# A change to a kernel

A Trainium2 kernel in raw Bass. Each change is traced through the code before it is run; then its result is given, and at the end why.

## The inputs

From the reference program:

~~~python
kernel_name = 'mk_rec_standalone_d1_rec_r8_ae1014'
_drawn_inputs = setup_inputs
def setup_inputs(seed: int=0):
    np.random.seed(seed)
    _w = jnp.asarray
    def _rec_inputs():
        import jax
        import jax.numpy as jnp
        _rk = jax.random.key(seed)
        r_x0 = -0.000520686 + 1.00062 * jax.random.normal(jax.random.fold_in(_rk, 1), (2048, 32, 32), jnp.float32)
        return r_x0
    r_x0 = _rec_inputs()
    def _L0_rec_setup():
        import jax, jax.numpy as jnp
        import numpy as np
        B, M, D = (256, 32, 32)
        H1, H2 = (128, 64)
        def _cin_layer(x0, x, kernel):
            m = x0.shape[1]
            h_prev = x.shape[1]
            W = kernel.reshape(m, h_prev, kernel.shape[1])
            return jnp.einsum('bmd,bhd,mho->bod', x0, x, W)
        key = jax.random.key(seed)
        ks = jax.random.split(key, 5)
        x0 = jax.random.normal(ks[0], (B, M, D), dtype=jnp.float32)
        k1 = jax.random.normal(ks[1], (M * M, M), dtype=jnp.float32) * 0.05
        k2 = jax.random.normal(ks[2], (M * M, H1), dtype=jnp.float32) * 0.05
        k3 = jax.random.normal(ks[3], (M * H1, H2), dtype=jnp.float32) * 0.05
        kf = jax.random.normal(ks[4], (M + H1 + H2, 1), dtype=jnp.float32) * 0.05
        return {'x0': x0, 'k1': k1, 'k2': k2, 'k3': k3, 'kf': kf}
    _L0_rec_all = _L0_rec_setup()
    _L0_rec_in = {k: v for k, v in _L0_rec_all.items() if k in ('k1', 'k2', 'k3', 'kf')}
    del _L0_rec_all
    return {'r_x0': r_x0, 'L0_rec_k1': _L0_rec_in['k1'], 'L0_rec_k2': _L0_rec_in['k2'], 'L0_rec_k3': _L0_rec_in['k3'], 'L0_rec_kf': _L0_rec_in['kf']}
def setup_inputs(seed=0):
    import zlib
    import numpy as np
    out = dict(_drawn_inputs(seed))
    spreads = {}
    factors = {}
    for name, (base, spread) in spreads.items():
        noise = np.random.default_rng([zlib.crc32(name.encode()), seed]).standard_normal(out[name].shape)
        drawn = base * np.exp(spread * noise) if base else spread * noise
        out[name] = jnp.asarray(drawn.astype(out[name].dtype))
    for name, factor in factors.items():
        out[name] = (out[name] * factor).astype(out[name].dtype)
    return out
~~~

## The kernel

This version passes the check below.

~~~python
from contextlib import ExitStack
import numpy as np
import concourse.bass as bass
from concourse import mybir
F32 = mybir.dt.float32
BF16 = mybir.dt.bfloat16
ALU = mybir.AluOpType
ACT = mybir.ActivationFunctionType
AX = mybir.AxisListType
B, M, D = 2048, 32, 32
H1, H2 = 128, 64
G = M
Q = 4
P = Q * M
CHUNK = 512
CHUNKS = 4
SLAB = CHUNKS * CHUNK
SLABS = B * D // SLAB
PAIR = SLAB // 2
BCH = CHUNK // D
WRAP = 2 * M - 1
NBUF = 4
PARTS = 3
K3_PARTS = 2
ZERO, A, B_, C = (0, 0), (9, 2), (6, 6), (7, 8)
UV, UW, VW, WW = range(4)
TILES = 4
FIRST = {UV: (ZERO, A), UW: (ZERO, B_), VW: (A, C), WW: (B_, C)}
SECOND = {UW: (ZERO, C), VW: (A, B_)}
HALFWAY = slice((Q - 1) * M, P)
ORDERS = (FIRST, {t: pair[::-1] for t, pair in FIRST.items()})
FEATS = slice(0, (Q - 1) * M)
KZ, KF2, KF1, PICK, FOLD = (slice(*ends) for ends in (
    (0, 4 * M), (4 * M, 4 * M + 1), (4 * M + 1, 4 * M + 2), (4 * M + 2, 8 * M + 2), (8 * M + 2, 9 * M + 2)))
def index(pair, q, i):
    return tuple((i + first + step * q) % M for first, step in pair)
def rows_of_tables():
    orders = [[index(FIRST[t], q, i) for q in range(Q) for i in range(M)] for t in range(TILES)]
    rows = [[a * M + c for a, c in o] for o in orders] + [[c * M + a for a, c in o] for o in orders]
    return np.array(rows + [[(p % M) * (M + 1) for p in range(P)]])
def selections():
    pick = np.zeros((M, Q, M), np.float32)
    fold = np.zeros((Q, M, M), np.float32)
    home, fix = {}, np.zeros((P, 2, 2, P), np.float32)
    for q in range(Q):
        for i in range(M):
            for m in index((B_, C), q, i):
                pick[m, q, i] += 1
                fold[q, i, m] -= 1
            for n, t in enumerate((UV, WW)):
                home[frozenset(index(FIRST[t], q, i))] = (n, q * M + i)
    for source, t in enumerate((UW, VW)):
        for q in range(Q):
            for i in range(M):
                n, row = home[frozenset(index(SECOND[t], q, i))]
                fix[q * M + i, n, source, row] += (1, 0.5)[n]
    return (np.tile(pick.reshape(M, P), (CHUNKS, 1)),
            fix.reshape(P, 4 * P), fold.reshape(P, M))
def small(kf, pick, fold):
    kz = np.zeros((P, FOLD.stop), np.float32)
    kz[0:H2, M] = kz[H2:, M + 1] = kf[M + H1:, 0]
    kz[:, 2 * M:KZ.stop] = np.tile(np.eye(M, dtype=np.float32), (Q, 2))
    kz[:, KF2] = kf[M:M + H1]
    kz[:, KF1] = np.tile(kf[0:M], (Q, 1))
    kz[:, PICK] = pick
    kz[:, FOLD] = fold
    return kz
def wait(engine, semaphore, value):
    if not isinstance(value, int) or value > 0:
        engine.wait_ge(semaphore, value)
def cin_kernel(nc, u_rows, v_rows, x_chunks, k1g, k2t, k3p, kz, fixes, out):
    with ExitStack() as ctx:
        def sb(name, shape, dt=F32):
            return ctx.enter_context(nc.sbuf_tensor(name, shape, dt))
        def pb(name, shape):
            return ctx.enter_context(nc.psum_tensor(name, shape, F32))
        def sem(name):
            return ctx.enter_context(nc.semaphore(name))
        us = [sb(f"u_{n}", [P, SLAB]) for n in range(NBUF)]
        vs = [sb(f"v_{n}", [P, SLAB]) for n in range(NBUF)]
        xc = [sb(f"xc_{n}", [P, CHUNK]) for n in range(NBUF)]
        split = [sb(f"split_{p}", [P, PARTS, CHUNK], BF16) for p in range(2)]
        low = [sb(f"low_{p}", [P, CHUNK]) for p in range(2)]
        feat = [sb(f"feat_{p}", [P, SLAB]) for p in range(2)]
        prod = [sb(f"prod_{p}", [P, TILES, SLAB]) for p in range(2)]
        xsb = [sb(f"xsb_{p}", [P, CHUNK]) for p in range(2)]
        xy = [sb(f"xy_{p}", [P, CHUNK]) for p in range(2)]
        k3s = us[NBUF - 1][:].rearrange("p (k h) -> p k h", h=H1)
        k2s = vs[NBUF - 1][:, 0:M * G]
        kzs = sb("kzs", [P, FOLD.stop])
        tt = prod[1][:, UW:, :].rearrange("p t n -> p (t n)")[:, 0:(M + WRAP) * 2 * M]
        t_places = tt.rearrange("p (c a) -> p c a", a=2 * M)
        vts = sb("vts", [P, H1])
        idle = sb("idle", [P, CHUNK], BF16)
        vk = sb("vk", [H1, 2 * M])
        k1s = sb("k1s", [P, 2 * TILES + 1, G])
        w = sb("w", [P, TILES, 2 * G])
        wf = sb("wf", [P, G])
        kf1 = kzs[:, KF1]
        picks = sb("picks", [P, P], BF16)
        fixs = sb("fixs", [P, 4 * P])
        ones = sb("ones", [P, CHUNKS])
        sums = sb("sums", [P, SLABS * BCH])
        result = sb("result", [CHUNKS, SLABS * BCH])
        acc = [[pb(f"acc_{p}_{h}", [P, CHUNK]) for h in range(2)] for p in range(2)]
        rot = pb("rot", [P, SLAB])
        vt_ps, v_ps, t_ps = acc[0][1][:, 0:H1], acc[1][1][:, 0:WRAP], acc[0][0]
        sum_ps = acc[1][1][:, P:2 * P].rearrange("p (t g) -> p t g", g=G)
        fixes_ps = acc[1][0][:, P:P + 4 * G].rearrange("p (n g) -> p n g", g=2 * G)
        fold_ps = [acc[1][0][0:M, 2 * G:3 * G], acc[1][1][2 * M:3 * M, 2 * G:3 * G]]
        rest_ps = acc[1][1][2 * M:, 2 * G:3 * G]
        k2_in, kz_in, k3_in = sem("k2_in"), sem("kz_in"), [sem(f"k3_in{n}") for n in range(K3_PARTS)]
        fix_in, k1_in = sem("fix_in"), sem("k1_in")
        first_in = [[sem(f"first_in{s}{half}") for half in range(2)] for s in range(2)]
        uv_in = [sem(f"uv_in{n}") for n in range(NBUF)]
        xc_in = [sem(f"xc_in{n}") for n in range(NBUF)]
        stored = sem("stored")
        idle_ready, ones_ready = sem("idle_ready"), sem("ones_ready")
        tt_cleared, wf_cleared = sem("tt_cleared"), sem("wf_cleared")
        vt_ready, vts_ready, v_done, v_ready = (sem(n) for n in ("vt_ready", "vts_ready", "v_done", "v_ready"))
        t_ready, tt_ready, sum_ready = sem("t_ready"), [sem(f"tt_ready{n}") for n in range(2)], sem("sum_ready")
        w_ready = [sem(f"w_ready{h}") for h in range(2)]
        fix_ready, fixed = sem("fix_ready"), sem("fixed")
        fold_ready = [sem(f"fold_ready{h}") for h in range(2)]
        wf_ready = [sem(f"wf_ready{h}") for h in range(2)]
        picks_ready = sem("picks_ready")
        high_ready, mid_ready = sem("high_ready"), sem("mid_ready")
        low_ready, split_ready = sem("low_ready"), sem("split_ready")
        first_split = sem("first_split")
        rot_ready = sem("rot_ready")
        uv_ready = sem("uv_ready")
        squares_ready = sem("squares_ready")
        products_ready = sem("products_ready")
        feat_ready = sem("feat_ready")
        first_feat = sem("first_feat")
        taken = sem("taken")
        acc_ready = sem("acc_ready")
        x1_ready = sem("x1_ready")
        x1_copied = sem("x1_copied")
        xy_ready = sem("xy_ready")
        sums_ready = sem("sums_ready")
        logits_ready, result_ready = sem("logits_ready"), [sem(f"result_ready{n}") for n in range(2)]
        block = ctx.enter_context(nc.Block())
        def rows_of(x, s, rows, columns, first=0, width=None):
            return bass.AP(tensor=x.tensor, offset=s * (P * columns) + first,
                           ap=[[columns, rows], [1, width or columns]])
        def diagonal(pair, q, turn):
            (c, dc), (a, da) = pair
            at = ((0 if turn else M) + c + dc * q) * 2 * M + a + da * q
            return tt[:, at:at + (M - 1) * (2 * M + 1) + 1:2 * M + 1]
        def place_t(copy, tiles, ready):
            for j in tiles:
                copy(t_places[quad(j), M + j:2 * M:Q, :], t_ps[quad(j), :].rearrange("p (c a) -> p c a", a=2 * M)
                     ).then_inc(ready, 1)
        def await_read(engine, it, n):
            if n % 2:
                engine.wait_ge(taken, 2 * it + (n + 1) // 2)
            else:
                wait(engine, acc_ready, NBUF * it + n)
        def pair(n):
            return slice(n * PAIR, (n + 1) * PAIR)
        def chunk(c):
            return slice(c * CHUNK, (c + 1) * CHUNK)
        def quad(c):
            return slice(c * M, (c + 1) * M)
        K3_COUNT = M // 2 // K3_PARTS
        LOGIT_PARTS = [(0, SLABS - 1), (SLABS - 1, SLABS)]
        @block.sync
        def _(sp):
            def load_xc(s, n):
                sp.dma_start(xc[n][:], rows_of(x_chunks, s, P, CHUNK)).then_inc(xc_in[n], 16)
            def load(s, n):
                sp.dma_start(us[n][:], rows_of(u_rows, s, P, SLAB)).then_inc(uv_in[n], 16)
                sp.dma_start(vs[n][:], rows_of(v_rows, s, P, SLAB)).then_inc(uv_in[n], 16)
            def load_halves(s, half):
                for r, x in ((us, u_rows), (vs, v_rows)):
                    sp.dma_start(r[s][:, pair(half)], rows_of(x, s, P, SLAB, half * PAIR, PAIR)
                                 ).then_inc(first_in[s][half], 16)
            for n in range(K3_PARTS):
                ks = slice(n * K3_COUNT, (n + 1) * K3_COUNT)
                sp.dma_start(k3s[:, ks, :], k3p[:, ks, :]).then_inc(k3_in[n], 16)
            load_xc(0, 0)
            sp.dma_start(k2s, k2t).then_inc(k2_in, 16)
            sp.dma_start(k1s[:], k1g).then_inc(k1_in, 16)
            load_halves(0, 1)
            sp.dma_start(fixs[:], fixes).then_inc(fix_in, 16)
            load_xc(1, 1)
            load_halves(0, 0)
            load_xc(2, 2)
            load_halves(1, 1)
            load_halves(1, 0)
            load_xc(3, 3)
            load(2, 2)
            sp.wait_ge(t_ready, 1)
            load(3, 3)
            def fetch(s, n):
                if isinstance(s, int) and s == NBUF:
                    sp.wait_ge(first_split, 1)
                else:
                    sp.wait_ge(split_ready, s - NBUF)
                load_xc(s, n)
                read = 4 * (s - NBUF + 1)
                sp.wait_ge(uv_ready, read)
                sp.wait_ge(products_ready, read)
                if isinstance(s, int) and s == NBUF:
                    sp.wait_ge(first_feat, 2)
                else:
                    sp.wait_ge(feat_ready, s - NBUF)
                load(s, n)
            for n in range(NBUF):
                fetch(NBUF + n, n)
            with sp.Fori(2, SLABS // NBUF) as it:
                for n in range(NBUF):
                    fetch(NBUF * it + n, n)
            for n, (s0, s1) in enumerate(LOGIT_PARTS):
                sp.wait_ge(result_ready[n], 1)
                sp.dma_start(bass.AP(tensor=out.tensor, offset=s0 * CHUNKS * BCH,
                                     ap=[[BCH, CHUNKS], [CHUNKS * BCH, s1 - s0], [1, BCH]]),
                             result[:, s0 * BCH:s1 * BCH].rearrange("c (s n) -> c s n", n=BCH)).then_inc(stored, 16)
            sp.wait_ge(stored, 32)
        @block.scalar
        def _(act):
            def square_w(s, p, n):
                nc.scalar.activation(prod[p][:, WW, pair(n)], rot[:, pair(n)], ACT.Square).then_inc(squares_ready, 1)
            def square_fields(s, p, n):
                wait(act, acc_ready, s - 1)
                nc.scalar.activation(feat[p][FEATS, :], us[n][FEATS, :], ACT.Square)
            def copy_fields(p, n):
                nc.scalar.copy(feat[p][quad(3), :], us[n][quad(3), :]).then_inc(feat_ready, 1)
            def square_half(half):
                act.wait_ge(first_in[0][half], 32)
                nc.scalar.activation(feat[0][FEATS, pair(half)], us[0][FEATS, pair(half)], ACT.Square)
            def copy_half(half):
                nc.scalar.copy(feat[0][quad(3), pair(half)], us[0][quad(3), pair(half)]).then_inc(first_feat, 1)
            def split_high(s, p, n):
                wait(act, rot_ready, s - 1)
                nc.scalar.activation(split[p][:, 0, :], xc[n][:], ACT.Copy).then_inc(high_ready, 1)
            def split_mid(s, p):
                act.wait_ge(low_ready, s + 1)
                nc.scalar.activation(split[p][:, 1, :], low[p][:], ACT.Copy).then_inc(mid_ready, 1)
            def take_x1(s, p):
                act.wait_ge(x1_ready, s + 1)
                wait(act, xy_ready, s - 1)
                nc.scalar.copy(xsb[p][:], acc[p][0][:]).then_inc(x1_copied, 1)
            act.dma_start(kzs[:], kz).then_inc(kz_in, 16)
            act.wait_ge(xc_in[0], 16)
            split_high(0, 0, 0)
            split_mid(0, 0)
            act.wait_ge(t_ready, 1)
            act.wait_ge(tt_cleared, 1)
            place_t(nc.scalar.copy, range(1, Q), tt_ready[1])
            act.wait_ge(rot_ready, 1)
            square_w(0, 0, 0)
            act.wait_ge(xc_in[1], 16)
            split_high(1, 1, 1)
            act.wait_ge(sum_ready, 1)
            nc.scalar.copy(w[:, :, G:2 * G], sum_ps).then_inc(w_ready[1], 1)
            act.wait_ge(products_ready, 2)
            square_w(0, 0, 1)
            split_mid(1, 1)
            square_half(1)
            copy_half(1)
            act.wait_ge(xc_in[2], 16)
            split_high(2, 0, 2)
            square_half(0)
            act.wait_ge(rot_ready, 2)
            square_w(1, 1, 0)
            split_mid(2, 0)
            copy_half(0)
            act.wait_ge(products_ready, 6)
            square_w(1, 1, 1)
            for half in range(2):
                act.wait_ge(first_in[1][half], 32)
            square_fields(1, 1, 1)
            def step(it, n):
                s = NBUF * it + n
                p, q = n % 2, (n + 1) % 2
                take_x1(s - 1, q)
                if not isinstance(s, int) or s + 1 < SLABS:
                    act.wait_ge(rot_ready, s + 2)
                    await_read(act, it, n)
                    square_w(s + 1, q, 0)
                    m, turn = (n + 1) % NBUF, it + (n + 1) // NBUF
                    wait(act, uv_in[m], 32 * turn + (32 if m > 1 else 0))
                    if not isinstance(s, int) or s < SLABS - 2:
                        after = (n + 2) % NBUF
                        act.wait_ge(xc_in[after], 16 * (it + (n + 2) // NBUF + 1))
                        split_high(s + 2, p, after)
                    if isinstance(s, int) and s == 1:
                        copy_fields(1, 1)
                        split_mid(3, 1)
                    square_fields(s + 1, q, m)
                    if n % 2 == 0:
                        copy_fields(q, m)
                    act.wait_ge(products_ready, 4 * (s + 1) + 2)
                    square_w(s + 1, q, 1)
                    if not isinstance(s, int) or 1 < s < SLABS - 2:
                        split_mid(s + 2, p)
                    if n % 2:
                        copy_fields(q, m)
            for n in range(1, NBUF):
                step(0, n)
            with act.Fori(1, SLABS // NBUF - 1) as it:
                for n in range(NBUF):
                    step(it, n)
            for n in range(NBUF):
                step(SLABS // NBUF - 1, n)
            take_x1(SLABS - 1, (SLABS - 1) % 2)
            s0, s1 = LOGIT_PARTS[0]
            act.wait_ge(logits_ready, 1)
            nc.scalar.copy(result[:, s0 * BCH:s1 * BCH], rot[0:CHUNKS, s0 * BCH:s1 * BCH]).then_inc(result_ready[0], 1)
        @block.gpsimd
        def _(pool):
            def multiply_uv(p, n, half):
                nc.gpsimd.tensor_tensor(prod[p][:, UV, pair(half)], us[n][:, pair(half)], vs[n][:, pair(half)],
                                        ALU.mult).then_inc(uv_ready, 2)
            def split_low(s, p, n):
                pool.wait_ge(high_ready, s + 1)
                nc.gpsimd.tensor_tensor(low[p][:], xc[n][:], split[p][:, 0, :], ALU.subtract).then_inc(low_ready, 1)
            def split_last(s, p):
                pool.wait_ge(mid_ready, s + 1)
                nc.gpsimd.tensor_tensor(split[p][:, 2, :], low[p][:], split[p][:, 1, :], ALU.subtract
                                        ).then_inc(split_ready, 1)
            nc.gpsimd.memset(tt, 0.0).then_inc(tt_cleared, 1)
            pool.wait_ge(k1_in, 16)
            nc.gpsimd.tensor_tensor(w[:, :, 0:G], k1s[:, 0:TILES, :], k1s[:, TILES:2 * TILES, :], ALU.add
                                    ).then_inc(w_ready[0], 1)
            for half in (1, 0):
                pool.wait_ge(first_in[0][half], 32)
                multiply_uv(0, 0, half)
                if half == 1:
                    split_low(1, 1, 1)
                    split_last(1, 1)
            split_low(2, 0, 2)
            def step(it, n):
                s = NBUF * it + n
                if isinstance(s, int) and s + 1 == SLABS:
                    return
                m, turn = (n + 1) % NBUF, it + (n + 1) // NBUF
                wait(pool, uv_in[m], 32 * turn + (32 if m > 1 else 0))
                await_read(pool, it, n)
                for half in (1, 0):
                    if isinstance(s, int) and s == 0:
                        pool.wait_ge(first_in[1][half], 32)
                    multiply_uv((n + 1) % 2, m, half)
                    if isinstance(s, int) and s == 0:
                        if half == 1:
                            split_last(2, 0)
                    elif half == 1 and (not isinstance(s, int) or s < SLABS - 2):
                        split_low(s + 2, n % 2, (n + 2) % NBUF)
                if not isinstance(s, int) or 1 <= s < SLABS - 2:
                    split_last(s + 2, n % 2)
            for n in range(NBUF):
                step(0, n)
            with pool.Fori(1, SLABS // NBUF - 1) as it:
                for n in range(NBUF):
                    step(it, n)
            for n in range(NBUF):
                step(SLABS // NBUF - 1, n)
        @block.vector
        def _(dve):
            nc.vector.memset(idle[:], 0.0).then_inc(idle_ready, 1)
            nc.vector.memset(wf[:], 0.0).then_inc(wf_cleared, 1)
            nc.vector.memset(ones[:], 0.0).then_inc(ones_ready, 1)
            dve.wait_ge(ones_ready, 1)
            for c in range(CHUNKS):
                nc.vector.memset(ones[quad(c), c:c + 1], 1.0).then_inc(ones_ready, 1)
            dve.wait_ge(kz_in, 16)
            nc.vector.tensor_copy(vk[:, WRAP:], kzs[:, KF2]).then_inc(v_ready, 1)
            nc.vector.tensor_copy(picks[:], kzs[:, PICK]).then_inc(picks_ready, 1)
            def split_low(s):
                dve.wait_ge(high_ready, s + 1)
                nc.vector.tensor_tensor(low[s][:], xc[s][:], split[s][:, 0, :], ALU.subtract).then_inc(low_ready, 1)
            def split_last(s):
                dve.wait_ge(mid_ready, s + 1)
                nc.vector.tensor_tensor(split[s][:, 2, :], low[s][:], split[s][:, 1, :], ALU.subtract
                                        ).then_inc(first_split, 1)
            split_low(0)
            dve.wait_ge(vt_ready, 1)
            nc.vector.tensor_copy(vts[:], vt_ps).then_inc(vts_ready, 1)
            dve.wait_ge(v_done, 1)
            nc.vector.tensor_copy(vk[:, 0:WRAP], v_ps).then_inc(v_ready, 1)
            split_last(0)
            def subtract_fixes():
                dve.wait_ge(fix_ready, 2)
                for n, (t, share) in enumerate(((UV, 1.0), (WW, 0.5))):
                    nc.vector.scalar_tensor_tensor(w[:, t, :], w[:, t, :], share, fixes_ps[:, n, :], ALU.mult,
                                                   ALU.subtract).then_inc(fixed, 1)
            def multiply_w(s, p, n, halves=(1, 0)):
                for half in halves:
                    if isinstance(s, int) and s < 2:
                        dve.wait_ge(first_in[s][half], 32)
                    if half == 0:
                        dve.wait_ge(squares_ready, 2 * s + 1)
                    for t, r in ((UW, us), (VW, vs)):
                        nc.vector.tensor_tensor(prod[p][:, t, pair(half)], rot[:, pair(half)], r[n][:, pair(half)],
                                                ALU.mult).then_inc(products_ready, 1)
            def multiply_xy(s, p):
                dve.wait_ge(x1_copied, s + 1)
                dve.wait_ge(acc_ready, s + 1)
                wait(dve, sums_ready, s - 1)
                nc.vector.scalar_tensor_tensor(xy[p][:], acc[p][1][:], kf1, xsb[p][:], ALU.add, ALU.mult
                                               ).then_inc(xy_ready, 1)
                dve.wait_ge(xy_ready, s + 1)
                nc.vector.tensor_reduce(sums[:, bass.ds(s * BCH, BCH)], xy[p][:].rearrange("p (b d) -> p b d", d=D),
                                        AX.X, ALU.add).then_inc(sums_ready, 1)
            dve.wait_ge(t_ready, 1)
            dve.wait_ge(tt_cleared, 1)
            place_t(nc.vector.tensor_copy, range(1), tt_ready[0])
            dve.wait_ge(rot_ready, 1)
            multiply_w(0, 0, 0, (1,))
            subtract_fixes()
            multiply_w(0, 0, 0, (0,))
            dve.wait_ge(wf_cleared, 1)
            dve.wait_ge(fold_ready[0], 1)
            nc.vector.tensor_tensor(wf[quad(0), :], k1s[quad(0), 2 * TILES, :], fold_ps[0], ALU.add
                                    ).then_inc(wf_ready[0], 1)
            dve.wait_ge(fold_ready[1], 1)
            nc.vector.tensor_copy(wf[2 * M:, :], rest_ps).then_inc(wf_ready[1], 1)
            def step(it, n):
                s = NBUF * it + n
                p, q = n % 2, (n + 1) % 2
                if not isinstance(s, int) or s >= 1:
                    multiply_xy(s - 1, q)
                if not isinstance(s, int) or s < SLABS - 1:
                    dve.wait_ge(rot_ready, s + 2)
                    m, turn = (n + 1) % NBUF, it + (n + 1) // NBUF
                    wait(dve, uv_in[m], 32 * turn + (32 if m > 1 else 0))
                    multiply_w(s + 1, q, m)
            for n in range(NBUF):
                step(0, n)
            with dve.Fori(1, SLABS // NBUF - 1) as it:
                for n in range(NBUF):
                    step(it, n)
            for n in range(NBUF):
                step(SLABS // NBUF - 1, n)
            multiply_xy(SLABS - 1, (SLABS - 1) % 2)
            s0, s1 = LOGIT_PARTS[1]
            dve.wait_ge(logits_ready, 2)
            nc.vector.tensor_copy(result[:, s0 * BCH:s1 * BCH], rot[0:CHUNKS, CHUNK:CHUNK + (s1 - s0) * BCH]
                                  ).then_inc(result_ready[1], 1)
        @block.tensor
        def _(pe):
            def rotate(p):
                for part in range(PARTS):
                    for c in range(CHUNKS):
                        mm = nc.tensor.matmul(rot[:, chunk(c)], picks[quad(c), :], split[p][quad(c), part, :],
                                              start=(part == 0), stop=(part == PARTS - 1))
                mm.then_inc(rot_ready, 1)
            def contract(s, h, p, tiles, first):
                for t in tiles:
                    if t == UV:
                        pe.wait_ge(uv_ready, 4 * s + 4)
                    elif t == WW:
                        pe.wait_ge(squares_ready, 2 * s + 2)
                    else:
                        pe.wait_ge(products_ready, 4 * s + (3 if t == UW else 4))
                    for c in range(CHUNKS):
                        mm = nc.tensor.matmul(acc[p][h][quad(c), :], w[:, t, h * G:(h + 1) * G], prod[p][:, t, chunk(c)],
                                              start=(t == first), stop=(first is None and t == tiles[-1]),
                                              skip_group_check=True)
                return mm
            def features(p, opens=False):
                for h, rows in enumerate((slice(0, 2 * M), slice(2 * M, 4 * M))):
                    for c in range(CHUNKS):
                        mm = nc.tensor.matmul(acc[p][h][quad(c), :], wf[rows, :], feat[p][rows, chunk(c)], start=opens,
                                              stop=not opens, skip_group_check=True)
                    if h == 0 and not opens:
                        mm.then_inc(x1_ready, 1)
                if not opens:
                    mm.then_inc(acc_ready, 1)
            def fixes_of_w():
                for n in range(2):
                    for source, t in enumerate((UW, VW)):
                        at = (2 * n + source) * P
                        mm = nc.tensor.matmul(fixes_ps[:, n, :], fixs[:, at:at + P], w[:, t, :],
                                              start=(source == 0), stop=(source == 1))
                    mm.then_inc(fix_ready, 1)
            def tables_of_t():
                for t in range(TILES):
                    parts = [[(order[t], turn) for n, order in enumerate(ORDERS) if (n, t, q) != (1, VW, Q - 1)
                              for turn in range(1 + (order[t][0][0] + order[t][0][1] * q > 0))] for q in range(Q)]
                    for k in range(max(len(of) for of in parts)):
                        for q, of in enumerate(parts):
                            if k < len(of):
                                mm = nc.tensor.matmul(sum_ps[quad(q), t, :], diagonal(of[k][0], q, of[k][1]),
                                                      kzs[:, 2 * M:3 * M], start=(k == 0), stop=(k == len(of) - 1),
                                                      skip_group_check=True)
                mm.then_inc(sum_ready, 1)
            def fold(h):
                pe.wait_ge(fixed, 2)
                mm = nc.tensor.matmul(fold_ps[h], kzs[:, FOLD], w[:, WW, h * G:(h + 1) * G], start=True,
                                      stop=(h == 0), skip_group_check=True)
                if h == 1:
                    nc.tensor.matmul(fold_ps[1], diagonal((ZERO, ZERO), 0, 0), kzs[:, 2 * M:3 * M], start=False,
                                     stop=True, skip_group_check=True)
                    mm = nc.tensor.matmul(rest_ps[M:, :], t_places[:, M:2 * M, WRAP], kzs[:, 2 * M:3 * M], start=True,
                                          stop=True, skip_group_check=True)
                mm.then_inc(fold_ready[h], 1)
            def logits(n):
                s0, s1 = LOGIT_PARTS[n]
                nc.tensor.matmul(rot[0:CHUNKS, n * CHUNK:n * CHUNK + (s1 - s0) * BCH], ones[:],
                                 sums[:, s0 * BCH:s1 * BCH], start=True, stop=True).then_inc(logits_ready, 1)
            def keep_clock_up(bank, count):
                for _ in range(count):
                    nc.tensor.matmul(bank[:], idle[:, 0:P], idle[:], start=True, stop=True)
            pe.wait_ge(idle_ready, 1)
            keep_clock_up(acc[1][0], 10)
            pe.wait_ge(kz_in, 16)
            for n in range(K3_PARTS):
                pe.wait_ge(k3_in[n], 16)
                for j in range(K3_COUNT):
                    k = n * K3_COUNT + j
                    mm = nc.tensor.matmul(vt_ps[quad(k % Q), :], kzs[:, M - 2 * k:2 * M - 2 * k], k3s[:, k, :],
                                          start=(k < Q), stop=(k >= M // 2 - Q), skip_group_check=True)
                if n == 0:
                    keep_clock_up(acc[1][0], 3)
            mm.then_inc(vt_ready, 1)
            keep_clock_up(acc[1][0], 2)
            pe.wait_ge(vts_ready, 1)
            nc.tensor.matmul(v_ps, vts[:], kzs[:, 2 * M:2 * M + WRAP], start=True, stop=True).then_inc(v_done, 1)
            keep_clock_up(acc[1][0], 2)
            pe.wait_ge(v_ready, 2)
            pe.wait_ge(k2_in, 16)
            for c in range(M):
                at = c // Q * 2 * M
                mm = nc.tensor.matmul(t_ps[quad(c % Q), at:at + 2 * M], k2s[:, c * G:(c + 1) * G], vk[:],
                                      start=True, stop=True, skip_group_check=True)
            mm.then_inc(t_ready, 1)
            keep_clock_up(acc[0][1], 2)
            pe.wait_ge(picks_ready, 1)
            pe.wait_ge(first_split, 1)
            rotate(0)
            pe.wait_ge(tt_ready[0], 1)
            pe.wait_ge(tt_ready[1], 3)
            tables_of_t()
            for h in range(2):
                pe.wait_ge(w_ready[h], 1)
            pe.wait_ge(fix_in, 16)
            fixes_of_w()
            fold(0)
            contract(0, 0, 0, (WW,), WW)
            fold(1)
            contract(0, 1, 0, (WW,), WW)
            contract(0, 0, 0, (UW, VW), WW)
            pe.wait_ge(split_ready, 1)
            rotate(1)
            contract(0, 1, 0, (UW, VW), WW)
            contract(0, 0, 0, (UV,), WW)
            contract(0, 1, 0, (UV,), WW).then_inc(taken, 1)
            pe.wait_ge(first_feat, 2)
            for h in range(2):
                pe.wait_ge(wf_ready[h], 1)
            features(0)
            def step(it, n):
                s = NBUF * it + n
                p = n % 2
                if not isinstance(s, int) or s + 1 < SLABS:
                    pe.wait_ge(split_ready, s + 1)
                    pe.wait_ge(products_ready, 4 * s + 4)
                    pe.wait_ge(squares_ready, 2 * s + 2)
                    rotate((n + 1) % 2)
                tiles = (UV, WW, UW, VW)
                wait(pe, xy_ready, s - 1)
                if isinstance(s, int) and s == 1:
                    for h in range(2):
                        contract(1, h, 1, (WW, UW, VW, UV), WW)
                    pe.wait_ge(feat_ready, 1)
                    features(1)
                    return
                if n % 2:
                    contract(s, 0, p, tiles, None).then_inc(x1_ready, 1)
                    contract(s, 1, p, tiles, None).then_inc(acc_ready, 1)
                    return
                contract(s, 0, p, tiles, UV)
                contract(s, 1, p, tiles[:-1], UV)
                pe.wait_ge(xy_ready, s)
                pe.wait_ge(feat_ready, s + 1)
                contract(s, 1, p, tiles[-1:], UV).then_inc(taken, 1)
                features(p)
                features(1 - p, opens=True)
            for n in range(1, NBUF):
                step(0, n)
            with pe.Fori(1, SLABS // NBUF - 1) as it:
                for n in range(NBUF):
                    step(it, n)
            for n in range(NBUF):
                step(SLABS // NBUF - 1, n)
            pe.wait_ge(ones_ready, 1 + CHUNKS)
            pe.wait_ge(sums_ready, SLABS - 1)
            logits(0)
            pe.wait_ge(sums_ready, SLABS)
            logits(1)
def kernel(r_x0, L0_rec_k1, L0_rec_k2, L0_rec_k3, L0_rec_kf):
    import concourse.bacc as bacc
    from concourse.bass_utils import run_bass_kernel_spmd
    x = np.asarray(r_x0).transpose(1, 0, 2).reshape(M, SLABS, SLAB).transpose(1, 0, 2)
    pick, fixes, fold = selections()
    k1g = np.asarray(L0_rec_k1)[rows_of_tables()]
    k1g[TILES + VW, HALFWAY] = 0
    def shifted(shift):
        first, step = shift
        return np.ascontiguousarray(x[:, [(i + first + step * q) % M for q in range(Q) for i in range(M)]])
    arrays = {
        "u_rows": shifted(ZERO),
        "v_rows": shifted(A),
        "x_chunks": np.ascontiguousarray(x.reshape(SLABS, M, CHUNKS, CHUNK).transpose(0, 2, 1, 3)),
        "k1g": np.ascontiguousarray(k1g.transpose(1, 0, 2)),
        "k2t": np.ascontiguousarray(np.asarray(L0_rec_k2).T),
        "k3p": np.ascontiguousarray(np.asarray(L0_rec_k3).reshape(M // 2, 2, H1, H2).transpose(1, 3, 0, 2)
                                    ).reshape(P, M // 2, H1),
        "kz": small(np.asarray(L0_rec_kf), pick, fold),
        "fixes": fixes,
    }
    nc = bacc.Bacc("TRN2", target_bir_lowering=False, num_devices=1)
    ins = [nc.dram_tensor(n, a.shape, mybir.dt.from_np(a.dtype), kind="ExternalInput").ap()
           for n, a in arrays.items()]
    out = nc.dram_tensor("logit", (B, 1), F32, kind="ExternalOutput").ap()
    cin_kernel(nc, *ins, out)
    return run_bass_kernel_spmd(nc, [arrays], core_ids=[0]).results[0]["logit"]
~~~

## The check

Each version is built for the chip and then run in the instruction-level simulator with its race detector on. The run must end, and the outputs must be finite and agree with the reference within bounds. A version can fail by a data race, a semaphore race, a deadlock, NaN or inf, wrong values, a read of memory that it has not written, or a refusal by the build. The simulator fills memory that was never written with NaN and refuses most reads of bytes that still belong to an earlier tile.

## Change 1, to the kernel above

~~~diff
--- before.py
+++ after.py
@@ -27,6 +27,7 @@
 TILES = 4
 FIRST = {UV: (ZERO, A), UW: (ZERO, B_), VW: (A, C), WW: (B_, C)}
 SECOND = {UW: (ZERO, C), VW: (A, B_)}
+LOWER, UPPER = slice(0, 2 * M), slice(2 * M, P)
 HALFWAY = slice((Q - 1) * M, P)
 ORDERS = (FIRST, {t: pair[::-1] for t, pair in FIRST.items()})
 FEATS = slice(0, (Q - 1) * M)
@@ -96,6 +97,7 @@
         k1s = sb("k1s", [P, 2 * TILES + 1, G])
         w = sb("w", [P, TILES, 2 * G])
         wf = sb("wf", [P, G])
+        wy = sb("wy", [2 * M, G])
         kf1 = kzs[:, KF1]
         picks = sb("picks", [P, P], BF16)
         fixs = sb("fixs", [P, 4 * P])
@@ -107,8 +109,8 @@
         vt_ps, v_ps, t_ps = acc[0][1][:, 0:H1], acc[1][1][:, 0:WRAP], acc[0][0]
         sum_ps = acc[1][1][:, P:2 * P].rearrange("p (t g) -> p t g", g=G)
         fixes_ps = acc[1][0][:, P:P + 4 * G].rearrange("p (n g) -> p n g", g=2 * G)
-        fold_ps = [acc[1][0][0:M, 2 * G:3 * G], acc[1][1][2 * M:3 * M, 2 * G:3 * G]]
-        rest_ps = acc[1][1][2 * M:, 2 * G:3 * G]
+        fold_ps = acc[1][0][0:2 * M, 2 * G:3 * G]
+        rest_ps = acc[1][1][:, 2 * G:3 * G]
         k2_in, kz_in, k3_in = sem("k2_in"), sem("kz_in"), [sem(f"k3_in{n}") for n in range(K3_PARTS)]
         fix_in, k1_in = sem("fix_in"), sem("k1_in")
         first_in = [[sem(f"first_in{s}{half}") for half in range(2)] for s in range(2)]
@@ -116,13 +118,13 @@
         xc_in = [sem(f"xc_in{n}") for n in range(NBUF)]
         stored = sem("stored")
         idle_ready, ones_ready = sem("idle_ready"), sem("ones_ready")
-        tt_cleared, wf_cleared = sem("tt_cleared"), sem("wf_cleared")
+        tt_cleared = sem("tt_cleared")
         vt_ready, vts_ready, v_done, v_ready = (sem(n) for n in ("vt_ready", "vts_ready", "v_done", "v_ready"))
         t_ready, tt_ready, sum_ready = sem("t_ready"), [sem(f"tt_ready{n}") for n in range(2)], sem("sum_ready")
         w_ready = [sem(f"w_ready{h}") for h in range(2)]
         fix_ready, fixed = sem("fix_ready"), sem("fixed")
         fold_ready = [sem(f"fold_ready{h}") for h in range(2)]
-        wf_ready = [sem(f"wf_ready{h}") for h in range(2)]
+        wf_ready, wy_ready = [sem(f"wf_ready{h}") for h in range(2)], sem("wy_ready")
         picks_ready = sem("picks_ready")
         high_ready, mid_ready = sem("high_ready"), sem("mid_ready")
         low_ready, split_ready = sem("low_ready"), sem("split_ready")
@@ -159,6 +161,10 @@
                 wait(engine, acc_ready, NBUF * it + n)
         def pair(n):
             return slice(n * PAIR, (n + 1) * PAIR)
+        def part(half):
+            return slice(half * CHUNK // 2, (half + 1) * CHUNK // 2)
+        def by_chunk(x):
+            return x[:].rearrange("p (c n) -> p c n", n=CHUNK)
         def chunk(c):
             return slice(c * CHUNK, (c + 1) * CHUNK)
         def quad(c):
@@ -227,6 +233,10 @@
                 nc.scalar.activation(feat[p][FEATS, :], us[n][FEATS, :], ACT.Square)
             def copy_fields(p, n):
                 nc.scalar.copy(feat[p][quad(3), :], us[n][quad(3), :]).then_inc(feat_ready, 1)
+            def copy_odd_fields(p, n):
+                for half, q in ((1, 0), (0, 3)):
+                    copy = nc.scalar.copy(by_chunk(feat[p])[quad(q), :, part(half)], by_chunk(us[n])[quad(q), :, part(half)])
+                copy.then_inc(feat_ready, 1)
             def square_half(half):
                 act.wait_ge(first_in[0][half], 32)
                 nc.scalar.activation(feat[0][FEATS, pair(half)], us[0][FEATS, pair(half)], ACT.Square)
@@ -291,7 +301,7 @@
                         split_mid(3, 1)
                     square_fields(s + 1, q, m)
                     if n % 2 == 0:
-                        copy_fields(q, m)
+                        copy_odd_fields(q, m)
                     act.wait_ge(products_ready, 4 * (s + 1) + 2)
                     square_w(s + 1, q, 1)
                     if not isinstance(s, int) or 1 < s < SLABS - 2:
@@ -360,7 +370,6 @@
         @block.vector
         def _(dve):
             nc.vector.memset(idle[:], 0.0).then_inc(idle_ready, 1)
-            nc.vector.memset(wf[:], 0.0).then_inc(wf_cleared, 1)
             nc.vector.memset(ones[:], 0.0).then_inc(ones_ready, 1)
             dve.wait_ge(ones_ready, 1)
             for c in range(CHUNKS):
@@ -411,12 +420,12 @@
             multiply_w(0, 0, 0, (1,))
             subtract_fixes()
             multiply_w(0, 0, 0, (0,))
-            dve.wait_ge(wf_cleared, 1)
             dve.wait_ge(fold_ready[0], 1)
-            nc.vector.tensor_tensor(wf[quad(0), :], k1s[quad(0), 2 * TILES, :], fold_ps[0], ALU.add
+            nc.vector.tensor_tensor(wf[0:2 * M, :], k1s[0:2 * M, 2 * TILES, :], fold_ps, ALU.add
                                     ).then_inc(wf_ready[0], 1)
             dve.wait_ge(fold_ready[1], 1)
-            nc.vector.tensor_copy(wf[2 * M:, :], rest_ps).then_inc(wf_ready[1], 1)
+            nc.vector.tensor_copy(wf[2 * M:, :], rest_ps[2 * M:, :]).then_inc(wf_ready[1], 1)
+            nc.vector.tensor_copy(wy[:], rest_ps[0:2 * M, :]).then_inc(wy_ready, 1)
             def step(it, n):
                 s = NBUF * it + n
                 p, q = n % 2, (n + 1) % 2
@@ -460,15 +469,21 @@
                                               start=(t == first), stop=(first is None and t == tiles[-1]),
                                               skip_group_check=True)
                 return mm
-            def features(p, opens=False):
-                for h, rows in enumerate((slice(0, 2 * M), slice(2 * M, 4 * M))):
-                    for c in range(CHUNKS):
-                        mm = nc.tensor.matmul(acc[p][h][quad(c), :], wf[rows, :], feat[p][rows, chunk(c)], start=opens,
-                                              stop=not opens, skip_group_check=True)
-                    if h == 0 and not opens:
-                        mm.then_inc(x1_ready, 1)
-                if not opens:
-                    mm.then_inc(acc_ready, 1)
+            def feature(p, h, weights, rows, opens, columns=slice(0, CHUNK)):
+                for c in range(CHUNKS):
+                    mm = nc.tensor.matmul(acc[p][h][quad(c), columns], weights[rows, :],
+                                          by_chunk(feat[p])[rows, c, columns], start=opens, stop=not opens,
+                                          skip_group_check=True)
+                return mm
+            def features(p):
+                feature(p, 0, wf, quad(0), False).then_inc(x1_ready, 1)
+                feature(p, 1, wf, UPPER, False).then_inc(acc_ready, 1)
+            def features_of_two(p):
+                feature(p, 1, wf, UPPER, False)
+                feature(1 - p, 1, wy, LOWER, True, part(1))
+                feature(p, 0, wf, quad(0), False).then_inc(x1_ready, 1)
+                feature(1 - p, 0, wf, quad(1), True).then_inc(acc_ready, 1)
+                feature(1 - p, 1, wf, UPPER, True, part(0))
             def fixes_of_w():
                 for n in range(2):
                     for source, t in enumerate((UW, VW)):
@@ -489,13 +504,16 @@
                 mm.then_inc(sum_ready, 1)
             def fold(h):
                 pe.wait_ge(fixed, 2)
-                mm = nc.tensor.matmul(fold_ps[h], kzs[:, FOLD], w[:, WW, h * G:(h + 1) * G], start=True,
-                                      stop=(h == 0), skip_group_check=True)
+                for q in (0, 1) if h == 0 else (1, 2):
+                    mm = nc.tensor.matmul((fold_ps if h == 0 else rest_ps)[quad(q), :], kzs[:, FOLD],
+                                          w[:, WW, h * G:(h + 1) * G], start=True, stop=(h == 0), skip_group_check=True)
                 if h == 1:
-                    nc.tensor.matmul(fold_ps[1], diagonal((ZERO, ZERO), 0, 0), kzs[:, 2 * M:3 * M], start=False,
-                                     stop=True, skip_group_check=True)
-                    mm = nc.tensor.matmul(rest_ps[M:, :], t_places[:, M:2 * M, WRAP], kzs[:, 2 * M:3 * M], start=True,
-                                          stop=True, skip_group_check=True)
+                    for q in (1, 2):
+                        nc.tensor.matmul(rest_ps[quad(q), :], diagonal((ZERO, ZERO), 0, 0), kzs[:, 2 * M:3 * M],
+                                         start=False, stop=True, skip_group_check=True)
+                    for q in (0, 3):
+                        mm = nc.tensor.matmul(rest_ps[quad(q), :], t_places[:, M:2 * M, WRAP], kzs[:, 2 * M:3 * M],
+                                              start=True, stop=True, skip_group_check=True)
                 mm.then_inc(fold_ready[h], 1)
             def logits(n):
                 s0, s1 = LOGIT_PARTS[n]
@@ -551,6 +569,7 @@
             pe.wait_ge(first_feat, 2)
             for h in range(2):
                 pe.wait_ge(wf_ready[h], 1)
+            pe.wait_ge(wy_ready, 1)
             features(0)
             def step(it, n):
                 s = NBUF * it + n
@@ -577,8 +596,7 @@
                 pe.wait_ge(xy_ready, s)
                 pe.wait_ge(feat_ready, s + 1)
                 contract(s, 1, p, tiles[-1:], UV).then_inc(taken, 1)
-                features(p)
-                features(1 - p, opens=True)
+                features_of_two(p)
             for n in range(1, NBUF):
                 step(0, n)
             with pe.Fori(1, SLABS // NBUF - 1) as it:
~~~

### Trace

1. Hunks in order.
- New slices `LOWER`, `UPPER`; new SBUF tensor `wy` of [64, 32], 128 bytes a partition.
- `fold_ps` becomes rows 0:64 of `acc[1][0]`, columns 64:96. `rest_ps` becomes all rows of `acc[1][1]`, columns 64:96.
- `wf_cleared` and its memset and wait go. `wy_ready` comes.
- Helpers `part` (0:256 or 256:512) and `by_chunk`.
- `copy_odd_fields` replaces `copy_fields` in even steps of the scalar queue and touches `feat[1]`.
- Vector: `wf[0:64]`, `wf[64:]` and `wy` are written from the fold banks.
- Tensor: `feature`, `features`, `features_of_two`; `fold` writes more quadrants; one wait on `wy_ready`.

2. Is every byte of `wf` still written without the memset? `wf[0:2 * M, :]` comes from the add and `wf[2 * M:, :]` from the copy. That is rows 0:64 and 64:128, all 128. `wy` gets rows 0:64. The old zero rows 32:64 now hold the same diagonal weights, since the `k1g` index is `(p % M) * (M + 1)`. `features` reads only `quad(0)` for h = 0, so they are not counted twice.

3. Who writes the PSUM that these read? `fold(0)` writes quadrants 0 and 1 of `acc[1][0]`, matching `fold_ps`. `fold(1)` writes quadrants 1 and 2 with `start=True`, then adds the diagonal with `start=False`, then quadrants 0 and 3 with `start=True`. No open group shares a quadrant with a later start. The last matmul carries `fold_ready[1]`. The vector queue waits on it before both copies, and each add has one PSUM input.

4. May the tensor queue overwrite these banks during the vector reads? It waits on both `wf_ready` and on `wy_ready` before `features(0)`. Between the folds and those waits it writes `acc[0][*]` and `rot`. The line `pe.wait_ge(wy_ready, 1)` closes this.

5. Slabs 0 and 1. Slab 0 uses `square_half` and `copy_half`, giving squares in rows 0:96 and x in 96:128. `features(0)` reads rows 0:32 and 64:128, all written. Slab 1 still uses `copy_fields(1, 1)`, and `features(1)` follows `pe.wait_ge(feat_ready, 1)`. Both hold the old layout.

6. Slab 3, first odd slab of the new kind. Scalar step(0, 2): s = 2, q = 1, m = 3. `square_fields(3, 1, 3)` waits for `acc_ready` at 2 and writes `feat[1][FEATS, :]`, rows 0:96, columns 0:2048. Then `copy_odd_fields(1, 3)` writes, for `(1, 0)`, rows 0:32 at columns 256:512 of each chunk, and for `(0, 3)`, rows 96:128 at columns 0:256 of each chunk.

7. Does the first copy overlap the square? Yes: rows 0:32, columns 256:512, 768:1024, 1280:1536 and 1792:2048 of `feat[1]` are written by both. `square_fields` ends in an activation with no `then_inc`. Between them stands no wait at all: `if n % 2 == 0` follows directly. Is the queue order enough? ScalarE starts instructions in FIFO order, but the measured timing in the Trainium skill's ScalarE page has back-to-back ACTIVATEs overlapping by about 93 ns. The skill does not state that one's writes land before the next one's begin.

8. How does this code treat such pairs elsewhere? `memset(ones)` is followed by `dve.wait_ge(ones_ready, 1)` before the same queue writes `ones[quad(c), ...]`. `multiply_xy` waits on its own `sums_ready` before rewriting `xy[p]`, and on its own `xy_ready` before the reduce. The removed `wf_cleared` guarded the same kind of pair. Same-queue write-after-write and write-after-read are thus ordered by semaphores there. The old scalar pair, rows 0:96 and rows 96:128, was disjoint and needed none. The new pair is unordered to a detector that goes by completion. It recurs in each even step: s = 2, 4, and up to 30, where slab 31 is filled.

9. Does `features_of_two` read the right rows? At s = 2 the tensor queue waits for `feat_ready` at 3, covering slabs 1, 2 and 3. For slab 3, `wy` rows 0:32 meet x in columns 256:512 and rows 32:64 meet squares. `wf[quad(1)]` meets squares in rows 32:64. `wf[UPPER]` meets squares in 64:96 and x in 96:128 at columns 0:256. Unwritten or stale columns 256:512 of quad 3 are not read. The contents fit.

10. Do the written-bits hold? `feature(1 - p, 1, wy, LOWER, True, part(1))` starts on `acc[1][1]`, quadrant c, columns 256:512. Later `feature(1 - p, 1, wf, UPPER, True, part(0))` starts on the same bank and quadrant, columns 0:256. The skill's PSUM page says a first-flag matmul clears the bits of the whole 2 KiB bank over the quadrants written. So the bits of 256:512 go clear while the data stay.

11. What follows at s = 3? `contract(3, 1, 1, tiles, None)` has `start=(t == first)` false for every tile. The UV matmul adds on columns 0:256 but overwrites 256:512, losing the x and x² terms of the second output. Half the columns of slabs 3, 5, ..., 31 are then short in `multiply_xy`, which reaches `sums` and the logits. That is finite and wrong.

12. Do the moved increments expose a buffer? `acc_ready` for even s now sits before the last four matmuls, which read `feat[1]` for slab s + 1. That buffer is rewritten for slab s + 3 after `acc_ready` reaches s + 2, which is incremented by `contract(s + 1, 1, ...)`, later in the tensor queue. The vector read of `acc[p][1]` follows matmuls issued before the increment. Opening `acc[1 - p]` is covered by `pe.wait_ge(xy_ready, s)`. The two matmul sets from different row tiles on `acc[1][1]` have eight others between them. No deadlock: `x1_ready` and `acc_ready` each still rise once a slab.

13. Weighing. Two faults stand. The overlapping scalar writes into `feat[1]` come first, in step s = 2, with no semaphore between them on any schedule. The cleared bits act at s = 3 and would show only in the final comparison. The forecast is a data race on `feat[1]` rows 0:32, with wrong values as the next outcome if the detector accepts queue order for writes.

Verdict before the run: it fails with a data race (chance of passing: 6 in 100).

### Result

The version failed with a data race.

~~~text
RaceCondition: Single-core race (core 0)
WRITE(feat_1) without proper synchronization with prior op WRITE(feat_1) which is Activation instruction #32, but this WRITE is only synchronized with Activation instructions through #27.
Prior Instruction I-265 : ACT Activation wait:S[acc_ready]>=2 out=[dt.float32@feat_1_set:[[2048, 96], [1, 2048]]] in=[dt.float32@u_3_set:[[2048, 96], [1, 2048]], 0, 1, 0] func=ActivationFunctionType.Square 
Current Instruction I-266 : ACT TensorCopy out=[dt.float32@feat_1_set+256:[[2048, 32], [512, 4], [1, 256]]] in=[dt.float32@u_3_set+256:[[2048, 32], [512, 4], [1, 256]]] 
~~~

## Trying a fix

Step 7 found it: #32 (I-265) squares slab 3 into rows 0:96 of `feat_1`; I-266 rewrites rows 0:32, with Activation order known only through #27. A completion wait or an explicit drain must separate them, preserving the layout. Steps 10 and 11 hold too: the second opening start must go.

~~~diff
--- before.py
+++ after.py
@@ -135,4 +135,5 @@
         products_ready = sem("products_ready")
         feat_ready = sem("feat_ready")
+        fields_squared = sem("fields_squared")
         first_feat = sem("first_feat")
         taken = sem("taken")
@@ -231,5 +232,5 @@
             def square_fields(s, p, n):
                 wait(act, acc_ready, s - 1)
-                nc.scalar.activation(feat[p][FEATS, :], us[n][FEATS, :], ACT.Square)
+                return nc.scalar.activation(feat[p][FEATS, :], us[n][FEATS, :], ACT.Square)
             def copy_fields(p, n):
                 nc.scalar.copy(feat[p][quad(3), :], us[n][quad(3), :]).then_inc(feat_ready, 1)
@@ -300,6 +301,8 @@
                         copy_fields(1, 1)
                         split_mid(3, 1)
-                    square_fields(s + 1, q, m)
+                    squared = square_fields(s + 1, q, m)
                     if n % 2 == 0:
+                        squared.then_inc(fields_squared, 1)
+                        act.wait_ge(fields_squared, 2 * it + n // 2)
                         copy_odd_fields(q, m)
                     act.wait_ge(products_ready, 4 * (s + 1) + 2)
@@ -470,9 +473,9 @@
                                               skip_group_check=True)
                 return mm
-            def feature(p, h, weights, rows, opens, columns=slice(0, CHUNK)):
+            def feature(p, h, weights, rows, opens, columns=slice(0, CHUNK), joins=False):
                 for c in range(CHUNKS):
                     mm = nc.tensor.matmul(acc[p][h][quad(c), columns], weights[rows, :],
-                                          by_chunk(feat[p])[rows, c, columns], start=opens, stop=not opens,
-                                          skip_group_check=True)
+                                          by_chunk(feat[p])[rows, c, columns], start=opens and not joins,
+                                          stop=not opens, skip_group_check=True)
                 return mm
             def features(p):
@@ -484,5 +487,5 @@
                 feature(p, 0, wf, quad(0), False).then_inc(x1_ready, 1)
                 feature(1 - p, 0, wf, quad(1), True).then_inc(acc_ready, 1)
-                feature(1 - p, 1, wf, UPPER, True, part(0))
+                feature(1 - p, 1, wf, UPPER, True, part(0), joins=True)
             def fixes_of_w():
                 for n in range(2):
~~~

The square's own increment now precedes the overlapping copy. Even steps 2, 4, 6 wait for 1, 2, 3, which is `2 * it + n // 2`, so no count deadlocks. The first opening clears each bank quadrant; the joining matmuls overwrite columns 0:256 and keep the bits of 256:512. The main remaining risk is a simulator that clears bits more narrowly, leaving stale sums, or a race hidden until now. One semaphore is added. Chance of passing: 83 in 100.

The patched version failed with a data race.

~~~text
PsumBankConflict: PSUM bank conflict (core 0): PE WRITE(acc_1_1) and the earlier PE WRITE(acc_1_1) both use PSUM bank 3, partitions 0-31, and nothing orders them: the earlier instruction is PE instruction #299 and engine PE is only synchronized with PE instructions through #262. PSUM collision: two Tensor Engine matmuls from different row tiles (stationary operands at SBUF partitions 0 and 64, tiling mode 64x32) write the same PSUM bank quadrant (partitions 0-31 and 0-31) without ordering. The PE array runs different row tiles of one tiling mode concurrently; on trn2 this is NRT error 1004 (PSUM_COLLISION) at 4 or more fp32 columns per matmul and silently wrong sums at 1-2 columns. Order the two with a semaphore wait, or put them on different banks. (neuron-cc's scheduler fences such pairs, in a pass concourse does not run; Tile serializes the accesses to each PSUM bank.)
[cut]
~~~

### A second try, on top of the first

The run shows that the race on `feat_1` is gone and that another fault, which it hid, now shows; the message is cut after its advice. In `features_of_two`, for slab 3 at s = 2, `wy` over `LOWER` writes `acc_1_1` in row tile 0, and `wf` over `UPPER` later writes the same bank in row tile 64. With c = 0 both reach partitions 0-31. The earlier write is PE #299, while PE is ordered only through #262. The eight matmuls between carry increments but no wait, so they order nothing. The change's split of one bank over two row tiles set it off. The bank must stay shared, so a completion wait or an explicit drain is needed. The other feature pairs use different banks, or reuse one after `xy_ready`. Putting the increment on the last `wy` matmul names exactly that set.

~~~diff
--- before.py
+++ after.py
@@ -136,4 +136,5 @@
         feat_ready = sem("feat_ready")
         fields_squared = sem("fields_squared")
+        half_opened = sem("half_opened")
         first_feat = sem("first_feat")
         taken = sem("taken")
@@ -482,9 +483,10 @@
                 feature(p, 0, wf, quad(0), False).then_inc(x1_ready, 1)
                 feature(p, 1, wf, UPPER, False).then_inc(acc_ready, 1)
-            def features_of_two(p):
+            def features_of_two(p, turn):
                 feature(p, 1, wf, UPPER, False)
-                feature(1 - p, 1, wy, LOWER, True, part(1))
+                feature(1 - p, 1, wy, LOWER, True, part(1)).then_inc(half_opened, 1)
                 feature(p, 0, wf, quad(0), False).then_inc(x1_ready, 1)
                 feature(1 - p, 0, wf, quad(1), True).then_inc(acc_ready, 1)
+                pe.wait_ge(half_opened, turn)
                 feature(1 - p, 1, wf, UPPER, True, part(0), joins=True)
             def fixes_of_w():
@@ -600,5 +602,5 @@
                 pe.wait_ge(feat_ready, s + 1)
                 contract(s, 1, p, tiles[-1:], UV).then_inc(taken, 1)
-                features_of_two(p)
+                features_of_two(p, 2 * it + n // 2)
             for n in range(1, NBUF):
                 step(0, n)
~~~

The last `wy` matmul raises `half_opened` once per even step, and the wait asks for 1, 2, 3 at s = 2, 4, 6. The increment precedes its wait in one queue, so it cannot deadlock, and the next increment follows that wait. The four `UPPER` writes then start after the four `LOWER` ones completed. Remaining risks are the written-bits of columns 0:256, first exercised now, and one more semaphore; both look small. Chance of passing: 84 in 100.

The patched version passed the check.

The run confirms the patched version in the simulator; it was not run on a chip. The patch cures the fault: both orders now rest on completion counts, and one start opens each quadrant of `acc[1][1]`. No run tested the `joins` hunk alone. Given up are the overlap of square and copies, where the pass over rows 96:128 waits although it is disjoint, and that of the `LOWER` and last `UPPER` matmuls.

## Why change 1 failed

Two ScalarE writes to the same bytes need a synchronisation that covers the earlier one; the first message supplies that rule, and place on the ScalarE queue does not meet it. Before the change, `square_fields` and `copy_fields` filled disjoint rows.

The second message gives the rule for TensorE: two row tiles of one tiling mode may not write one bank quadrant without ordering. Before the change, the feature matmuls gave each bank one row tile, with a single full-width opening.

Harm from the ScalarE pair on a chip is unclear: the ScalarE page of the Trainium skill gives back-to-back ACTIVATEs an overlap of about 93 ns, which by itself does not show which of two writes lands last. For row tiles that write one bank quadrant at the same time, the skill's PSUM page records error 1004 at four or more fp32 columns per matmul, and these have 256. Whether the two sets here would meet on a chip, with eight matmuls between them, no run shows.

The trace in hindsight. Step 7 decided the first race, and step 6 had the exact extents. The result settles the doubt in steps 7 and 8: queue order does not count for this pair.

Steps 10 and 11 name another fault, the cleared written-bits. The PSUM page supports it, but no run showed it. In the patched version `part(1)` opens the bank, and `part(0)` is later written without the start flag, so it overwrites on clear bits.

Step 12 counts eight matmuls between the two row tiles on `acc[1][1]`. The count is right but is no synchronisation, and the first try's run failed on exactly that pair. The patched version adds a wait on `half_opened`. Step 13's "Two faults stand" is thus one short, since it leaves out the row tiles.

To carry over. When a change may make two writes of one queue other than TensorE's overlap, intersect both rows and columns, and where they meet look for a wait or an explicit drain that covers the completion of the first. When one PSUM bank is opened in two column halves that are both added to later, check that in each 32-partition quadrant of the bank only the first matmul carries the start flag. Check also that a wait or an explicit drain, not a number of matmuls in between, separates writes to one bank quadrant from different row tiles of one tiling mode.
